# A change to a kernel

A Trainium2 kernel in Tile for eight cores. Each change is traced through the code before it is run; then its result is given, and at the end why.

## The inputs

From the reference program:

~~~python
kernel_name = 'mk_vit_tower_d1_tok_img1024_r4_7aa954'
~~~

The reference program's inputs, by name, type and shape, before any split over the cores:

~~~text
x: bfloat16 [64, 96, 96, 3]
L0_tok_W: bfloat16 [768, 256]
L0_attn_latent_w: bfloat16 [256, 72]
L0_attn_latent_b: bfloat16 [72]
L0_attn_Wd_w: bfloat16 [16, 256, 72]
L0_attn_Wd_b: bfloat16 [16, 72]
L0_attn_out_w: bfloat16 [1152, 256]
L0_attn_out_b: bfloat16 [256]
L0_ffn_w_gate: bfloat16 [1024, 256]
L0_ffn_w_up: bfloat16 [1024, 256]
L0_ffn_w_down: bfloat16 [256, 1024]
~~~

## The kernel

This version passes the check below.

~~~python
from contextlib import ExitStack
import ml_dtypes
import numpy as np
import concourse.bass as bass
from concourse import mybir
BF = mybir.dt.bfloat16
F16 = mybir.dt.float16
F32 = mybir.dt.float32
ALU = mybir.AluOpType
ACT = mybir.ActivationFunctionType
AX = mybir.AxisListType
T = 36
H, L, C, I = 16, 72, 256, 1024
CH = [(0, 3), (3, 3), (6, 2)]
MAGIC = 1536.0
GSC = 2.0 ** -10
EIGHT = ("core_a", "core_b", "hbm")
def input_shard_spec():
    return {
        "x": (EIGHT, None, None, None),
        "L0_ffn_w_gate": (EIGHT, None),
        "L0_ffn_w_up": (EIGHT, None),
        "L0_ffn_w_down": (None, EIGHT),
    }
def _const_np():
    m = np.zeros((128, 128 + 14 * T), np.float32)
    m[:, :128] = np.eye(128)
    mk = m[:, 128:].reshape(128, 14, T)
    s = np.arange(T)
    for p in range(128):
        for g in range(12):
            mk[p, g] = np.where(s <= 8 * (g % 4) + p // 16, 0.0, -1e30)
        for g in (12, 13):
            mk[p, g] = np.where(s <= 32 + (p % 64) // 16, 0.0, -1e30)
    return m.astype(ml_dtypes.bfloat16)
class Sched:
    LAT = {"PE": 200, "V": 170, "S": 170, "G": 170}
    WARM = 5100
    def __init__(self, engines, psum, fill):
        self.fill = fill
        self.engines = engines
        self.psum = psum
        self.ops = []
        self.chunk = 0
    def op(self, eng, cost, fn, r=(), w=(), alloc=None, at=0, lat=0, chunk=None):
        self.ops.append(dict(eng=eng, cost=cost, fn=fn, r=list(r), w=list(w), alloc=alloc, at=at, lat=lat, chunk=self.chunk if chunk is None else chunk, i=len(self.ops)))
    @staticmethod
    def cost(op, e):
        n, k = op["cost"] if isinstance(op["cost"], tuple) else (op["cost"], 1)
        if e == "PE":
            return n / 1.95
        if e == "V":
            return 70 + n / 0.96 / k
        if e == "S":
            return 70 + n / 1.2
        return 100 + n / 0.9
    def prepare(self):
        ops = self.ops
        writers, users = {}, {}
        for o in ops:
            o["deps"] = set()
            for k in o["r"]:
                assert k in writers, (k, o["i"])
                o["deps"].update(writers[k])
                users.setdefault(k, []).append(o["i"])
            for k in o["w"]:
                writers.setdefault(k, []).append(o["i"])
                users.setdefault(k, []).append(o["i"])
            o["deps"].discard(o["i"])
            o["c"] = {e: self.cost(o, e) for e in (("V", "S") if o["eng"] == "VS" else (o["eng"],))}
        self.users = users
        self.succ = succ = {o["i"]: [] for o in ops}
        for o in ops:
            for d in o["deps"]:
                succ[d].append(o["i"])
        self.tail = tail = {}
        for o in reversed(ops):
            e = min(o["c"], key=o["c"].get)
            tail[o["i"]] = o["c"][e] + self.LAT[e] + o["lat"] + max((tail[s] for s in succ[o["i"]]), default=0)
        banks = {o["alloc"][1] for o in ops if o["alloc"]}
        for o in ops:
            o["banks"] = [k for k in o["r"] if k in banks and o["eng"] != "PE"]
    def plan(self, prio, near=200):
        ops, users = self.ops, self.users
        held = {}
        free = {e: 0.0 for e in self.LAT}
        free["PE"] = 600.0
        done, out = {}, []
        slots = {t: [None] * n for t, n in self.psum.items()}
        turn = {t: 0 for t in self.psum}
        need = {o["i"]: len(o["deps"]) for o in ops}
        ready = {o["i"]: o["at"] for o in ops if not o["deps"]}
        while ready:
            cand = []
            for i, rd in ready.items():
                o = ops[i]
                if o["alloc"]:
                    tag = o["alloc"][0]
                    sl = slots[tag]
                    prev = sl[turn[tag] % len(sl)]
                    if prev is not None:
                        us = users[prev]
                        if any(u not in done for u in us):
                            continue
                        rd = max(rd, max(done[u] for u in us))
                for k in o["banks"]:
                    if k in held:
                        rd = max(rd, held[k] + 100)
                for e, c in o["c"].items():
                    st = rd if rd > free[e] else free[e]
                    if e == "PE" and st < self.WARM:
                        c *= 1.63
                    cand.append((st, st + c, prio[i], i, e))
            assert cand, "stuck"
            first = min(cand)[0] + near
            best = max((c for c in cand if c[0] <= first), key=lambda c: (c[2], -c[1], -c[3]))
            st, en, _, i, e = min((c for c in cand if c[3] == best[3]), key=lambda c: c[1])
            o = ops[i]
            if o["alloc"]:
                tag, key = o["alloc"]
                slots[tag][turn[tag] % len(slots[tag])] = key
                turn[tag] += 1
            for k in o["banks"]:
                held[k] = en
            free[e] = en
            done[i] = en + self.LAT[e] + o["lat"]
            out.append((st, en, i, e))
            del ready[i]
            for s in self.succ[i]:
                need[s] -= 1
                if not need[s]:
                    ready[s] = max([ops[s]["at"]] + [done[d] for d in ops[s]["deps"]])
        assert len(out) == len(ops), "stuck"
        return max(done.values()), out
    def default(self, bonus=8000):
        return [self.tail[o["i"]] + bonus * (2 - o["chunk"]) for o in self.ops]
    def emit(self, order):
        last = 600.0
        for st, en, i, e in order:
            if e == "PE":
                if last < self.WARM:
                    self.fill(int((min(st, self.WARM) - last) * 0.95 / 214))
                gap = st - max(last, self.WARM)
                if gap > 250:
                    self.fill(int((gap - 100) * 0.55 / 131))
                last = en
            self.ops[i]["fn"](self.engines[e])
def kernel(tc, ins, outs):
    nc = tc.nc
    x = ins["x"]
    out = outs[0]
    V, S, G, PE = nc.vector, nc.scalar, nc.gpsimd, nc.tensor
    with ExitStack() as ctx:
        big = ctx.enter_context(tc.sbuf_pool(name="big", bufs=1))
        p_tr = ctx.enter_context(tc.psum_pool(name="p_tr", bufs=2))
        p_g = ctx.enter_context(tc.psum_pool(name="p_g", bufs=4))
        p_w = ctx.enter_context(tc.psum_pool(name="p_w", bufs=1))
        p_s = ctx.enter_context(tc.psum_pool(name="p_s", bufs=1))
        ctx.enter_context(tc.manual_schedule())
        def sb(shape, dt, name):
            return big.tile(shape, dt, name=name)
        cidm = sb([128, 128 + 14 * T], BF, "cidm")
        idt = nc.inline_tensor(_const_np(), name="const_c")
        wsh = sb([128, 3, 256], BF, "wsh")
        bl = sb([32, L], BF, "bl")
        xs = sb([128, 3, 592], BF, "xs")
        wt = sb([128, 8, C], BF, "wt")
        lw = sb([128, 2, L], BF, "lw")
        wd = sb([128, H, 2, L], BF, "wd")
        obr = sb([128, C], BF, "obr")
        ow = sb([128, H, C], BF, "ow")
        zz = sb([128, 256], BF, "zz")
        xv = x.rearrange("b h w c -> (b h) (w c)").rearrange("(t p two) f -> p t (two f)", p=128, two=2)
        wv = ins["L0_tok_W"].rearrange("(p2 two qc) h -> two qc p2 h", two=2, qc=48)
        sync = nc.sync
        nc.scalar.preload_act_table_set("natural_log_exp_and_others")
        sync.dma_start(out=xs[:, 0, 0:576], in_=xv[:, 0])
        sync.dma_start(out=cidm[:, 0:128], in_=idt[:, 0:128])
        V.memset(zz[:], 0.0)
        V.memset(wt[32:64], 0.0)
        G.memset(wt[96:128], 0.0)
        V.memset(xs[:, :, 576:592], 0.0)
        V.memset(bl[:], 0.0)
        V.memset(obr[:], 0.0)
        V.memset(ow[64:128], 0.0)
        sync.dma_start(out=xs[:, 1, 0:576], in_=xv[:, 1])
        sync.dma_start(out=wt[0:48], in_=wv[0])
        sync.dma_start(out=wt[64:112], in_=wv[1])
        sync.dma_start(out=wsh[:, 0], in_=ins["L0_ffn_w_gate"][:, :])
        sync.dma_start(out=wsh[:, 1], in_=ins["L0_ffn_w_up"][:, :])
        sync.dma_start(out=wsh[:, 2].rearrange("p (k i) -> p k i", k=2), in_=ins["L0_ffn_w_down"].rearrange("(k p) i -> p k i", k=2))
        sync.dma_start(out=lw[:], in_=ins["L0_attn_latent_w"].rearrange("(p k) l -> p k l", k=2))
        sync.dma_start(out=xs[:, 2, 0:576], in_=xv[:, 2])
        for q in range(2):
            sync.dma_start(out=wd[:, 8 * q:8 * q + 8].rearrange("p h k l -> p h (k l)"),
                           in_=ins["L0_attn_Wd_w"][8 * q:8 * q + 8].rearrange("h (p k) l -> p h (k l)", k=2))
        sync.dma_start(out=bl[0:16], in_=ins["L0_attn_Wd_b"][:, :])
        sync.dma_start(out=bl[16:17], in_=ins["L0_attn_latent_b"].rearrange("(o l) -> o l", o=1))
        sync.dma_start(out=cidm[:, 128:], in_=idt[:, 128:])
        nc.sync.dma_start(out=ow[:L], in_=ins["L0_attn_out_w"].rearrange("(h l) c -> l h c", h=H))
        sync.dma_start(out=obr[0:1, :], in_=ins["L0_attn_out_b"].rearrange("(o l) -> o l", o=1))
        ident = cidm[:, 0:128]
        mask = cidm[:, 128:]
        identh = sb([128, 128], F16, "identh")
        onesf = sb([128, 128], F32, "onesf")
        e0 = sb([128, 128], BF, "e0")
        epsb = sb([128, 1], F32, "epsb")
        magb = sb([128, 1], F32, "magb")
        G.memset(epsb[:], 1e-5)
        G.memset(magb[:], -MAGIC)
        lne = sb([128, 1], F32, "lne")
        G.memset(lne[:], float(np.log(1e-5)))
        zTs = [sb([128, H, n * T], BF, f"zT{c}") for c, (i0, n) in enumerate(CH)]
        G.memset(onesf[:], 1.0)
        G.memset(e0[:], 0.0)
        G.memset(e0[0:1, :], 1.0)
        kvB, Ps = [], []
        for c, (i0, n) in enumerate(CH):
            kvB.append(sb([L, n, 192], BF, f"kvB{c}"))
            G.memset(kvB[c][:], 0.0)
        for c, (i0, n) in enumerate(CH):
            Ps.append(sb([128, 14 if n == 3 else 10, 64], BF, f"P{c}"))
            G.memset(Ps[c][:], 0.0)
        spare = p_w.tile([128, 512], F32, name="w")
        def fill(n):
            for i in range(n):
                PE.matmul(spare[:, 0:256], lhsT=zz[:, 0:128], rhs=zz[:], start=True, stop=True)
        sc = Sched({"PE": PE, "V": V, "S": S, "G": G}, {"tr": 2, "g": 4, "s": 1}, fill)
        op = sc.op
        pool = {"tr": p_tr, "g": p_g, "s": p_s}
        env = {}
        def copy(e, dst, src):
            if e is S:
                S.copy(dst, src)
            else:
                V.tensor_copy(dst, src)
        op("V", (128, 4), lambda e: V.tensor_copy(identh[:], ident), r=[], w=["identh"], at=3000)
        for c, (i0, n) in enumerate(CH):
            op("G", 1400, lambda e, c=c: G.memset(zTs[c][64:128], 0.0), w=[f"zT_{c}"], at=[6500, 8500, 12000][c])
        bT = sb([L, 8, H], BF, "bT")
        lbc = sb([L, 1], F32, "lbc")
        def f(e):
            env["pb"] = p_tr.tile([128, 1024], BF, name="tr")
            PE.transpose(env["pb"][:L, 0:32], bl[:], ident[:32, :32])
        op("PE", 64, f, w=["pb"], alloc=("tr", "pb"), at=10500)
        def f(e):
            V.tensor_copy(bT[:], env["pb"][:L, 0:16].unsqueeze(1).to_broadcast([L, 8, H]))
            V.tensor_copy(lbc[:], env["pb"][:L, 16:17])
        op("V", 220, f, r=["pb"], w=["bT", "lbc"])
        asum = sb([128, 3], F32, "asum")
        asums = sb([128, 8, 3], F32, "asums")
        op("V", 768, lambda e: V.tensor_reduce(out=asum[:], in_=wsh[:], axis=AX.X, op=ALU.add, apply_absolute_value=True), w=["asum"], at=5900, chunk=1)
        def f(e):
            with tc.collective(replica_groups=[list(range(8))], shared_outs=[asums[:]], sems=1) as cc:
                inc = cc.remote_dma_broadcast_einops(asums[:], asum[:], remote_sem=cc.sems[0], repeat="R p f -> S p R f")
                cc.wait_inc(cc.sems[0], inc, acquire=[asums[:]])
        op("G", 100, f, r=["asum"], w=["asums"], lat=3500)
        def f(e):
            env["pw"] = p_g.tile([128, 512], F32, name="g")
            PE.matmul(env["pw"][:, 0:24], lhsT=onesf[:], rhs=asums[:].rearrange("p r f -> p (r f)"), start=True, stop=True)
        op("PE", 256, f, r=["asums"], w=["pw"], alloc=("g", "pw"))
        mw = sb([128, 3], F32, "mw")
        rw = sb([128, 3], F32, "rw")
        K0 = sb([128, 1], F32, "K0")
        cdn = sb([128, 1], F32, "cdn")
        tq = sb([128, 3, 256], F16, "tq")
        tq2 = sb([128, 3, 256], F16, "tq2")
        tern = sb([128, 3, 256], BF, "tern")
        terns = sb([128, 8, 3, 256], BF, "terns")
        def f(e):
            V.tensor_reduce(out=mw[:], in_=env["pw"][:, 0:24].rearrange("p (r f) -> p f r", f=3), axis=AX.X, op=ALU.add)
            V.tensor_scalar(out=mw[:], in0=mw[:], scalar1=1.0 / (I * C), scalar2=1e-5, op0=ALU.mult, op1=ALU.max)
            V.reciprocal(rw[:], mw[:])
        op("V", 400, f, r=["pw"], w=["mw"], chunk=1)
        def f(e):
            for i in range(3):
                G.tensor_scalar(out=tq[:, i], in0=wsh[:, i], scalar1=rw[:, i:i + 1], scalar2=MAGIC, op0=ALU.mult, op1=ALU.add)
        op("G", 1200, f, r=["mw"], w=["tq"])
        op("V", (768, 4), lambda e: V.tensor_scalar(out=tq2[:], in0=tq[:], scalar1=MAGIC + 1.0, scalar2=MAGIC - 1.0, op0=ALU.min, op1=ALU.max), r=["tq"], w=["tq2"], chunk=1)
        def f(e):
            G.tensor_tensor(out=K0[:], in0=mw[:, 0:1], in1=mw[:, 0:1], op=ALU.mult)
            G.tensor_tensor(out=K0[:], in0=K0[:], in1=mw[:, 1:2], op=ALU.mult)
            G.tensor_scalar(out=K0[:], in0=K0[:], scalar1=2.0 ** 30 / 127.0 ** 3, scalar2=0.0, op0=ALU.mult, op1=ALU.add)
            G.tensor_scalar(out=cdn[:], in0=mw[:, 2:3], scalar1=1.0, scalar2=0.0, op0=ALU.mult, op1=ALU.add)
        op("G", 600, f, r=["mw"], w=["K0"])
        def f(e):
            env["ptw"] = p_tr.tile([128, 1024], F16, name="tr")
            for i in range(3):
                for k in range(2):
                    PE.transpose(env["ptw"][:, (2 * i + k) * 128:(2 * i + k + 1) * 128], tq2[:, i, 128 * k:128 * k + 128], identh[:])
        op("PE", 800, f, r=["tq2", "identh"], w=["ptw"], alloc=("tr", "ptw"))
        def f(e):
            d, s_ = tern[:].rearrange("p a b -> p (a b)"), env["ptw"][:, 0:768]
            if e is S:
                S.activation(d, s_, ACT.Identity, bias=magb[:])
            else:
                V.tensor_scalar(out=d, in0=s_, scalar1=-MAGIC, scalar2=None, op0=ALU.add)
        op("VS", 768, f, r=["ptw"], w=["tern"])
        def f(e):
            with tc.collective(replica_groups=[list(range(8))], shared_outs=[terns[:]], sems=1) as cc:
                inc = cc.remote_dma_broadcast_einops(terns[:].rearrange("p r a b -> p r (a b)"), tern[:].rearrange("p a b -> p (a b)"), remote_sem=cc.sems[0], repeat="R p f -> S p R f")
                cc.wait_inc(cc.sems[0], inc, acquire=[terns[:]])
        op("G", 100, f, r=["tern"], w=["terns"], lat=5500)
        xt = sb([128, 8, 48, 6], BF, "xt")
        xtf = xt[:].rearrange("q e g x -> q e (g x)")
        for t in range(3):
            def f(e, t=t):
                ps = env[f"px{t}"] = p_tr.tile([128, 1024], BF, name="tr")
                for px in range(6):
                    for k in range(2):
                        PE.transpose(ps[64 * k:64 * k + 64, px * 128:px * 128 + 128], xs[:, t, 288 * k + px * 48:288 * k + px * 48 + 64], ident)
            op("PE", 800, f, w=[f"px{t}"], alloc=("tr", f"px{t}"), chunk=[0, 0, 1][t], at=[2700, 3400, 6200][t])
            def f(e, t=t):
                src = env[f"px{t}"][:, 0:768].rearrange("q (x g e) -> q x g e", x=6, g=16)
                dst = xt[:, :, 16 * t:16 * t + 16, :].rearrange("q e g x -> q x g e")
                for hf in range(2):
                    copy(e, dst[:, 3 * hf:3 * hf + 3], src[:, 3 * hf:3 * hf + 3])
            op("VS", 840, f, r=[f"px{t}"], w=[f"xt{t}"], chunk=[0, 0, 1][t])
        xneed = [["xt0", "xt1"], ["xt1", "xt2"], ["xt2"]]
        of = [None] * 3
        ov = out.rearrange("(r b) t h -> r (b t) h", r=8)
        every = [sb([n * T, 8, C], BF, f"ev{c}") for c, (i0, n) in enumerate(CH)]
        def gather(c, i0, n):
            if "cc" not in env:
                env["cm"] = tc.collective(replica_groups=[list(range(8))], shared_outs=[e[:] for e in every], sems=3)
                env["cc"] = env["cm"].__enter__()
            cc = env["cc"]
            inc = cc.remote_dma_broadcast_einops(every[c][:], of[c][:n * T], remote_sem=cc.sems[c], repeat="R p f -> S p R f")
            cc.wait_inc(cc.sems[c], inc, acquire=[every[c][:]])
            nc.sync.dma_start(out=ov[:, i0 * T:(i0 + n) * T, :].rearrange("r p h -> p r h"), in_=every[c][:])
        for c, (i0, n) in enumerate(CH):
            sc.chunk = c
            _chunk(c, i0, n, locals())
        for c, (i0, n) in enumerate(CH):
            op("G", 200, lambda e, c=c, i0=i0, n=n: gather(c, i0, n), r=[f"of_{c}"], w=[f"out{c}"], lat=4000)
        sc.prepare()
        _, order = sc.plan(sc.default())
        sc.emit(order)
        if "cc" in env:
            env["cm"].__exit__(None, None, None)
def _chunk(c, i0, n, o):
    op, sb, env, copy = o["op"], o["sb"], o["env"], o["copy"]
    V, S, G, PE = o["V"], o["S"], o["G"], o["PE"]
    ident, identh, mask, e0, obr, epsb = o["ident"], o["identh"], o["mask"], o["e0"], o["obr"], o["epsb"]
    p_tr, p_g, p_s = o["p_tr"], o["p_g"], o["p_s"]
    terns, bT, lbc, wt, lw, wd, ow, xtf = o["terns"], o["bT"], o["lbc"], o["wt"], o["lw"], o["wd"], o["ow"], o["xtf"]
    K0, cdn, Ps, of = o["K0"], o["cdn"], o["Ps"], o["of"]
    kvB = o["kvB"][c]
    m = n * T
    t0 = i0 * T
    K = lambda s: f"{s}_{c}"
    ps = lambda s: env[K(s)]
    h0 = sb([128, C], F32, K("h0"))
    st = sb([128, 6], F32, K("st"))
    mv = sb([128, 2], F32, K("mv"))
    lnv = sb([128, 1], F32, K("lnv"))
    rstd = sb([128, 1], F32, K("rstd"))
    nn = sb([128, C], BF, K("nn"))
    nT = sb([128, 2, 128], BF, K("nT"))
    def f(e):
        p = env[K("tok")] = p_g.tile([128, 512], F32, name="g")
        for k in range(8):
            PE.matmul(p[:m, :C], lhsT=xtf[:, k, t0:t0 + m], rhs=wt[:, k, :], start=(k == 0), stop=(k == 7))
    op("PE", 8 * 256, f, r=o["xneed"][c], w=[K("tok")], alloc=("g", K("tok")), at=5100)
    def f(e):
        V.bn_stats(st[:m], ps("tok")[:m, :C])
        V.bn_aggr(mv[:m], st[:m])
    op("V", 445, f, r=[K("tok")], w=[K("mv")])
    op("S", 256, lambda e: S.copy(h0[:m], ps("tok")[:m, :C]), r=[K("tok"), K("mv")], w=[K("h0")])
    def f(e):
        S.activation(lnv[:m], mv[:m, 1:2], ACT.Ln, bias=epsb[:m])
        S.activation(rstd[:m], lnv[:m], ACT.Exp, scale=-0.5)
    op("S", 420, f, r=[K("mv")], w=[K("rstd")])
    op("V", 245, lambda e: V.tensor_scalar(out=nn[:m], in0=h0[:m], scalar1=mv[:m, 0:1], scalar2=rstd[:m, 0:1], op0=ALU.subtract, op1=ALU.mult),
       r=[K("h0"), K("rstd")], w=[K("nn")])
    def f(e):
        p = env[K("pn")] = p_tr.tile([128, 1024], BF, name="tr")
        nv = nn[:m].rearrange("t (p k) -> t k p", k=2)
        for k in range(2):
            PE.transpose(p[:, 128 * k:128 * k + m], nv[:, k], ident[:m, :m])
    op("PE", 2 * m, f, r=[K("nn")], w=[K("pn")], alloc=("tr", K("pn")))
    op("VS", (2 * m, 2), lambda e: copy(e, nT[:, :, :m], ps("pn")[:, 0:256].rearrange("p (k t) -> p k t", k=2)[:, :, :m]), r=[K("pn")], w=[K("nT")])
    kvz = sb([128, 2, n, L], BF, K("kvz"))
    def f(e):
        p = env[K("pkv")] = p_g.tile([128, 512], F32, name="g")
        for k in range(2):
            PE.matmul(p[:L, :m], lhsT=lw[:, k, :], rhs=nT[:, k, :m], start=(k == 0), stop=(k == 1))
    op("PE", 2 * m, f, r=[K("nT")], w=[K("pkv")], alloc=("g", K("pkv")), at=4500)
    def f(e):
        src = ps("pkv")[:L, :m].rearrange("l (i t) -> l i t", i=n)
        if e is S:
            S.activation(kvB[:, :, 64:100], src, ACT.Identity, bias=lbc[:, 0:1])
        else:
            V.tensor_scalar(out=kvB[:, :, 64:100], in0=src, scalar1=lbc[:, 0:1], scalar2=None, op0=ALU.add)
    op("VS", m + 70, f, r=[K("pkv"), "lbc"], w=[K("kvB")])
    def f(e):
        p = env[K("pkz")] = p_tr.tile([128, 1024], BF, name="tr")
        pv = p[:, 0:2 * n * L].rearrange("p (two i l) -> p two i l", two=2, i=n)
        for p_ in range(2):
            for a in range(n):
                PE.transpose(pv[:, p_, a], kvB[:, a, 64 * (1 - p_):64 * (1 - p_) + 128], ident[:L, :L])
    op("PE", 2 * n * L, f, r=[K("kvB")], w=[K("pkz")], alloc=("tr", K("pkz")))
    op("VS", (2 * n * L, 2), lambda e: copy(e, kvz[:].rearrange("p two i l -> p (two i l)"), ps("pkz")[:, 0:2 * n * L]), r=[K("pkz")], w=[K("kvz")])
    qT = sb([L, n * T, H], BF, K("qT"))
    for g in range(4):
        def f(e, g=g):
            p = env[K(f"pq{g}")] = p_g.tile([128, 512], F32, name="g")
            for j in range(4):
                for k in range(2):
                    PE.matmul(p[:L, j * m:(j + 1) * m], lhsT=wd[:, 4 * g + j, k, :], rhs=nT[:, k, :m], start=(k == 0), stop=(k == 1))
        op("PE", 8 * m, f, r=[K("nT")], w=[K(f"pq{g}")], alloc=("g", K(f"pq{g}")), at=[8600, 10200][g // 2])
        op("VS", 4 * m, lambda e, g=g: copy(e, qT[:, :, 4 * g:4 * g + 4].rearrange("l t h -> l h t"), ps(f"pq{g}")[:L, :4 * m].rearrange("l (h t) -> l h t", h=4)),
           r=[K(f"pq{g}")], w=[K("qT")])
    qTf = qT[:].rearrange("l t h -> l (t h)")
    ng = 14 if n == 3 else 9
    ngp = 14 if n == 3 else 10
    P = Ps[c]
    bTf = bT[:].rearrange("l t h -> l (t h)")
    def half(a):
        return 4 * n + a // 2, 64 * (a % 2)
    def f(e):
        p = env[K("S")] = p_s.tile([128, 512], F32, name="s")
        sv = p[:, :ng * T].rearrange("p (g s) -> p g s", g=ng)
        if n == 3:
            PE.matmul(p[:, :ng * T], lhsT=ident, rhs=mask, start=True, stop=False, skip_group_check=True)
        else:
            PE.matmul(p[:, :8 * T], lhsT=ident, rhs=mask[:, 0:8 * T], start=True, stop=False, skip_group_check=True)
            PE.matmul(p[:, 8 * T:9 * T], lhsT=ident, rhs=mask[:, 12 * T:13 * T], start=False, stop=False, skip_group_check=True)
        for a in range(n):
            kr = kvB[:, a, 64:100]
            PE.matmul(sv[:, 4 * a:4 * a + 4], lhsT=bTf, rhs=kr.unsqueeze(1).to_broadcast([L, 4, T]), start=False, stop=False, skip_group_check=True)
        for a in range(n):
            g, r0 = half(a)
            PE.matmul(sv[r0:r0 + 64, g], lhsT=bTf[:, 0:64], rhs=kvB[:, a, 64:100], start=False, stop=False, skip_group_check=True)
    op("PE", ng * T * 2 + 240, f, r=[K("kvB"), "bT"], w=[K("S")], alloc=("s", K("S")))
    def f(e):
        sv = ps("S")[:, :ng * T].rearrange("p (g s) -> p g s", g=ng)
        for a in range(n):
            for j in range(4):
                PE.matmul(sv[:, 4 * a + j], lhsT=qTf[:, a * 576 + 128 * j:a * 576 + 128 * j + 128], rhs=kvB[:, a, 64:100], start=False, stop=True, skip_group_check=True)
        for a in range(n):
            g, r0 = half(a)
            PE.matmul(sv[r0:r0 + 64, g], lhsT=qTf[:, a * 576 + 512:a * 576 + 576], rhs=kvB[:, a, 64:100], start=False, stop=True, skip_group_check=True)
    op("PE", 5 * n * 64 + 200, f, r=[K("qT"), K("S")], w=[K("S1")])
    nmx = sb([128, 14], BF, K("nmx"))
    ssum = sb([128, 14], F32, K("ssum"))
    rs = sb([128, 14], F32, K("rs"))
    def svw():
        return ps("S")[:, :ng * T].rearrange("p (g s) -> p g s", g=ng)
    op("V", ng * T, lambda e: V.tensor_reduce(out=nmx[:, :ng], in_=svw(), axis=AX.X, op=ALU.max, negate=True), r=[K("S1"), K("S")], w=[K("nmx")])
    op("PE", ng * T, lambda e: PE.matmul(svw(), lhsT=ident, rhs=nmx[:, :ng].unsqueeze(2).to_broadcast([128, ng, T]), start=False, stop=True, skip_group_check=True),
       r=[K("nmx"), K("S")], w=[K("S2")])
    op("S", ng * T, lambda e: S.activation(svw(), svw(), ACT.Exp, scale=0.25), r=[K("S2"), K("S")], w=[K("S3")])
    def f(e):
        V.tensor_reduce(out=ssum[:, :ng], in_=svw(), axis=AX.X, op=ALU.add)
        V.reciprocal(rs[:, :ng], ssum[:, :ng])
        V.tensor_tensor(out=P[:, :ng, 0:T], in0=svw(), in1=rs[:, :ng].unsqueeze(2).to_broadcast([128, ng, T]), op=ALU.mult)
    op("V", 2 * ng * T + 450, f, r=[K("S3"), K("S")], w=[K("P")])
    PT = sb([128, 7, 128], BF, K("PT"))
    np_ = ngp // 2
    def f(e):
        p = env[K("pP")] = p_tr.tile([128, 1024], BF, name="tr")
        for i in range(np_):
            PE.transpose(p[:, 128 * i:128 * i + 128], P[:, 2 * i:2 * i + 2, :].rearrange("p g s -> p (g s)"), ident)
    op("PE", np_ * 128, f, r=[K("P")], w=[K("pP")], alloc=("tr", K("pP")))
    PTf = PT[:].rearrange("p i r -> p (i r)")
    op("VS", (128 * np_, 2), lambda e: copy(e, PTf[:, :128 * np_], ps("pP")[:, :128 * np_]), r=[K("pP")], w=[K("PT")])
    zTf = o["zTs"][c]
    zT = zTf[:L]
    def f(e):
        p = env[K("psh")] = p_g.tile([128, 512], F32, name="g")
        for a in range(n):
            g = 4 * n + a // 2
            c0 = (g // 2) * 128 + 64 * (a % 2)
            PE.matmul(p[:L, 64 * a:64 * a + 64], lhsT=kvz[:, g % 2, a, :], rhs=PTf[:, c0:c0 + 64], start=True, stop=True)
    op("PE", n * 64, f, r=[K("PT"), K("kvz")], w=[K("psh")], alloc=("g", K("psh")))
    def f(e):
        copy(e, zT.rearrange("l h (a t) -> l a t h", a=n)[:, :, 32:36, :], ps("psh")[:L, 0:64 * n].rearrange("l (a t h) -> l a t h", a=n, h=H))
    op("VS", n * 64, f, r=[K("psh")], w=[K("zT")])
    for a in range(n):
        def f(e, a=a):
            p = env[K(f"py{a}")] = p_g.tile([128, 512], F32, name="g")
            pv = p[:L].rearrange("l (i two r) -> l two i r", i=2, two=2)
            for par in range(2):
                PE.matmul(pv[:, par], lhsT=kvz[:, par, a, :], rhs=PTf[:, 256 * a:256 * a + 256], start=True, stop=True)
        op("PE", 512, f, r=[K("PT"), K("kvz")], w=[K(f"py{a}")], alloc=("g", K(f"py{a}")))
        op("VS", 512, lambda e, a=a: copy(e, zT[:, :, a * T:a * T + 32].rearrange("l h t -> l t h"), ps(f"py{a}")[:L].rearrange("l (t h) -> l t h", h=H)),
           r=[K(f"py{a}")], w=[K("zT")])
    h1 = sb([128, C], F32, K("h1"))
    def f(e):
        p = env[K("po")] = p_g.tile([128, 512], F32, name="g")
        PE.matmul(p[:m, :C], lhsT=e0[:, :m], rhs=obr[:], start=True, stop=False)
        for h in range(H):
            PE.matmul(p[:m, :C], lhsT=zTf[:, h, :], rhs=ow[:, h, :], start=False, stop=(h == H - 1))
    op("PE", 17 * 256, f, r=[K("zT")], w=[K("po")], alloc=("g", K("po")), at=12500)
    op("V", 256, lambda e: V.tensor_tensor(out=h1[:m], in0=ps("po")[:m, :C], in1=h0[:m], op=ALU.add), r=[K("po"), K("h0")], w=[K("h1")])
    st2 = sb([128, 6], F32, K("st2"))
    mv2 = sb([128, 2], F32, K("mv2"))
    ln2 = sb([128, 1], F32, K("ln2"))
    rs2 = sb([128, 1], F32, K("rs2"))
    n2 = sb([128, C], F32, K("n2"))
    am = sb([128, 1], F32, K("am"))
    cx = sb([128, 1], F32, K("cx"))
    rx = sb([128, 1], F32, K("rx"))
    kk = sb([128, 1], F32, K("kk"))
    xq = sb([128, C], F16, K("xq"))
    xqT = sb([128, 2, 128], BF, K("xqT"))
    def f(e):
        V.bn_stats(st2[:m], h1[:m])
        V.bn_aggr(mv2[:m], st2[:m])
    op("V", 445, f, r=[K("h1")], w=[K("mv2")])
    def f(e):
        S.activation(ln2[:m], mv2[:m, 1:2], ACT.Ln, bias=epsb[:m])
        S.activation(rs2[:m], ln2[:m], ACT.Exp, scale=-0.5)
    op("S", 420, f, r=[K("mv2")], w=[K("rs2")])
    th = sb([128, 1], F32, K("th"))
    op("S", 140, lambda e: S.activation(th[:m], ln2[:m], ACT.Exp, scale=0.5, bias=o["lne"][:m]), r=[K("rs2")], w=[K("th")])
    def f(e):
        if e is S:
            S.activation(n2[:m], h1[:m], ACT.Identity, scale=-1.0, bias=mv2[:m, 0:1])
        else:
            e.tensor_scalar(out=n2[:m], in0=h1[:m], scalar1=-1.0, scalar2=mv2[:m, 0:1], op0=ALU.mult, op1=ALU.add)
    op("VS", (270, 1.5), f, r=[K("mv2"), K("h1")], w=[K("n2")])
    op("V", 260, lambda e: V.tensor_reduce(out=am[:m], in_=n2[:m], axis=AX.X, op=ALU.max, apply_absolute_value=True), r=[K("n2")], w=[K("am")])
    def f(e):
        V.tensor_scalar(out=rx[:m], in0=am[:m], scalar1=th[:m, 0:1], scalar2=-1.0 / 127.0, op0=ALU.max, op1=ALU.mult)
        V.reciprocal(rx[:m], rx[:m])
        V.tensor_scalar(out=xq[:m], in0=n2[:m], scalar1=rx[:m, 0:1], scalar2=MAGIC, op0=ALU.mult, op1=ALU.add)
    op("V", 256 + 370, f, r=[K("am"), K("th")], w=[K("xq")])
    k5 = sb([128, 1], F32, K("k5"))
    kc = sb([128, 1], F32, K("kc"))
    t2 = sb([128, 1], F32, K("t2"))
    def f(e):
        G.tensor_scalar(out=cx[:m], in0=am[:m], scalar1=rs2[:m, 0:1], scalar2=1e-5, op0=ALU.mult, op1=ALU.max)
        G.tensor_tensor(out=kk[:m], in0=cx[:m], in1=cx[:m], op=ALU.mult)
        G.tensor_tensor(out=cx[:m], in0=cx[:m], in1=K0[:m], op=ALU.mult)
        G.tensor_tensor(out=kk[:m], in0=kk[:m], in1=cx[:m], op=ALU.mult)
        G.tensor_scalar(out=k5[:m], in0=kk[:m], scalar1=1e5, scalar2=0.0, op0=ALU.mult, op1=ALU.add)
        G.tensor_tensor(out=kc[:m], in0=kk[:m], in1=cdn[:m], op=ALU.mult)
    op("G", 1200, f, r=[K("am"), K("rs2"), "K0"], w=[K("kk")])
    op("V", 30, lambda e: V.reciprocal(t2[:m], k5[:m]), r=[K("kk")], w=[K("t2")])
    def f(e):
        p = env[K("pxq")] = p_tr.tile([128, 1024], F16, name="tr")
        for k in range(2):
            PE.transpose(p[:, 128 * k:128 * k + m], xq[:m, 128 * k:128 * k + 128], identh[:m, :m])
    op("PE", 2 * m, f, r=[K("xq"), "identh"], w=[K("pxq")], alloc=("tr", K("pxq")))
    op("V", (2 * m, 2), lambda e: V.tensor_scalar(out=xqT[:, :, :m], in0=ps("pxq")[:, 0:256].rearrange("p (k t) -> p k t", k=2)[:, :, :m], scalar1=-MAGIC, scalar2=127.0, op0=ALU.add, op1=ALU.min),
       r=[K("pxq")], w=[K("xqT")])
    ab = sb([128, I], F32, K("ab"))
    ub = sb([128, I], F16, K("ub"))
    bb = sb([128, I], F16, K("bb"))
    hb = sb([128, I], F16, K("hb"))
    for q in range(2):
        cs = slice(512 * q, 512 * q + 512)
        for w in range(2):
            def f(e, q=q, w=w):
                p = env[K(f"gu{q}{w}")] = p_g.tile([128, 512], F32, name="g")
                for k in range(2):
                    PE.matmul(p[:m], lhsT=xqT[:, k, :m], rhs=terns[:, 4 * q:4 * q + 4, w, 128 * k:128 * k + 128], start=(k == 0), stop=(k == 1))
            op("PE", 1024, f, r=[K("xqT"), "terns"], w=[K(f"gu{q}{w}")], alloc=("g", K(f"gu{q}{w}")))
        op("S", 512, lambda e, q=q, cs=cs: S.activation(ab[:m, cs], ps(f"gu{q}0")[:m], ACT.Relu, scale=GSC), r=[K(f"gu{q}0")], w=[K(f"ab{q}")])
        op("S", 540, lambda e, cs=cs: S.activation(bb[:m, cs], ab[:m, cs], ACT.Square), r=[K(f"ab{q}")], w=[K(f"bb{q}")])
        op("S", 512, lambda e, q=q, cs=cs: S.activation(ub[:m, cs], ps(f"gu{q}1")[:m], ACT.Copy, scale=GSC), r=[K(f"gu{q}1")], w=[K(f"ub{q}")])
        op("V", (512, 2), lambda e, cs=cs: V.tensor_tensor(out=hb[:m, cs], in0=ub[:m, cs], in1=bb[:m, cs], op=ALU.mult), r=[K(f"ub{q}"), K(f"bb{q}")], w=[K(f"hb{q}")])
    hm = sb([128, 2], F32, K("hm"))
    rt = sb([128, 1], F32, K("rt"))
    dd = sb([128, 1], F32, K("dd"))
    od = sb([128, 1], F32, K("od"))
    hq = sb([128, I], F16, K("hq"))
    hqT = sb([128, 8, 128], BF, K("hqT"))
    for q in range(2):
        op("V", 512, lambda e, q=q: V.tensor_reduce(out=hm[:m, q:q + 1], in_=hb[:m, 512 * q:512 * q + 512], axis=AX.X, op=ALU.max, apply_absolute_value=True), r=[K(f"hb{q}")], w=[K(f"hm{q}")])
    op("V", 30, lambda e: V.tensor_scalar(out=hm[:m, 0:1], in0=hm[:m, 0:1], scalar1=t2[:m, 0:1], scalar2=None, op0=ALU.max), r=[K("hm0"), K("t2")], w=[K("hmt")])
    def f(e):
        V.tensor_scalar(out=dd[:m], in0=hm[:m, 1:2], scalar1=hm[:m, 0:1], scalar2=1.0 / 127.0, op0=ALU.max, op1=ALU.mult)
        V.reciprocal(rt[:m], dd[:m])
        V.tensor_scalar(out=hq[:m], in0=hb[:m], scalar1=rt[:m, 0:1], scalar2=MAGIC, op0=ALU.mult, op1=ALU.add)
    op("V", 755, f, r=[K("hmt"), K("hm1"), K("hb0"), K("hb1")], w=[K("hq")])
    op("S", 140, lambda e: S.activation(od[:m], dd[:m], ACT.Identity, scale=kc[:m]), r=[K("hq"), K("kk")], w=[K("od")])
    def f(e):
        p = env[K("phq")] = p_tr.tile([128, 1024], F16, name="tr")
        for k in range(8):
            PE.transpose(p[:, 128 * k:128 * k + m], hq[:m, 128 * k:128 * k + 128], identh[:m, :m])
    op("PE", 8 * m, f, r=[K("hq"), "identh"], w=[K("phq")], alloc=("tr", K("phq")))
    for q in range(2):
        op("V", (4 * m, 2), lambda e, q=q: V.tensor_scalar(out=hqT[:, 4 * q:4 * q + 4, :m], in0=ps("phq")[:].rearrange("p (k t) -> p k t", k=8)[:, 4 * q:4 * q + 4, :m], scalar1=-MAGIC, scalar2=127.0, op0=ALU.add, op1=ALU.min),
           r=[K("phq")], w=[K(f"hqT{q}")])
    ofc = of[c] = sb([128, C], BF, K("of"))
    def f(e):
        p = env[K("pd")] = p_g.tile([128, 512], F32, name="g")
        for k in range(4):
            PE.matmul(p[:m, :C], lhsT=hqT[:, k, :m], rhs=terns[:, k, 2], start=(k == 0), stop=False)
    op("PE", 4 * 256, f, r=[K("hqT0"), "terns"], w=[K("pd")], alloc=("g", K("pd")))
    def f(e):
        for k in range(4, 8):
            PE.matmul(ps("pd")[:m, :C], lhsT=hqT[:, k, :m], rhs=terns[:, k, 2], start=False, stop=(k == 7))
    op("PE", 4 * 256, f, r=[K("hqT1"), K("pd")], w=[K("pd")])
    op("V", 315, lambda e: V.scalar_tensor_tensor(out=ofc[:m], in0=ps("pd")[:m, :C], scalar=od[:m, 0:1], in1=h1[:m], op0=ALU.mult, op1=ALU.add),
       r=[K("pd"), K("od"), K("h1")], w=[K("of")])
~~~

## The check

Each version is built for the chip and then run in the instruction-level simulator with its race detector on. The run must end, and the outputs must be finite and agree with the reference within bounds. A version can fail by a data race, a semaphore race, a deadlock, NaN or inf, wrong values, a read of memory that it has not written, or a refusal by the build. The simulator fills memory that was never written with NaN and refuses most reads of bytes that still belong to an earlier tile. Tile gives a tile its slot at its first write; tiles of one tag take their slots in the order in which the code first writes them, while other ready work may be reordered; a deadlock over slots is found when the kernel is built.

## Change 1, to the kernel above

~~~diff
--- before.py
+++ after.py
@@ -23,18 +23,14 @@
         "L0_ffn_w_down": (None, EIGHT),
     }
 def _const_np():
-    m = np.zeros((128, 128 + 14 * T), np.float32)
+    m = np.zeros((128, 128 + T * H + T), np.float32)
     m[:, :128] = np.eye(128)
-    mk = m[:, 128:].reshape(128, 14, T)
-    s = np.arange(T)
-    for p in range(128):
-        for g in range(12):
-            mk[p, g] = np.where(s <= 8 * (g % 4) + p // 16, 0.0, -1e30)
-        for g in (12, 13):
-            mk[p, g] = np.where(s <= 32 + (p % 64) // 16, 0.0, -1e30)
+    key, query = np.arange(T)[:, None], np.arange(T)[None, :]
+    m[:T, 128:128 + T * H] = np.repeat(np.where(key <= query, 0.0, -1e30), H, axis=1)
+    m[:T, 128 + T * H:] = np.eye(T)
     return m.astype(ml_dtypes.bfloat16)
 class Sched:
-    LAT = {"PE": 200, "V": 170, "S": 170, "G": 170}
+    LAT = {"PE": 200, "V": 170, "S": 170, "G": 170, "D": 0}
     WARM = 5100
     def __init__(self, engines, psum, fill):
         self.fill = fill
@@ -53,7 +49,7 @@
             return 70 + n / 0.96 / k
         if e == "S":
             return 70 + n / 1.2
-        return 100 + n / 0.9
+        return 100 + n / 0.9 if e == "G" else n
     def prepare(self):
         ops = self.ops
         writers, users = {}, {}
@@ -144,7 +140,8 @@
                 if gap > 250:
                     self.fill(int((gap - 100) * 0.55 / 131))
                 last = en
-            self.ops[i]["fn"](self.engines[e])
+            if e != "D":
+                self.ops[i]["fn"](self.engines[e])
 def kernel(tc, ins, outs):
     nc = tc.nc
     x = ins["x"]
@@ -159,7 +156,7 @@
         ctx.enter_context(tc.manual_schedule())
         def sb(shape, dt, name):
             return big.tile(shape, dt, name=name)
-        cidm = sb([128, 128 + 14 * T], BF, "cidm")
+        cidm = sb([128, 128], BF, "cidm")
         idt = nc.inline_tensor(_const_np(), name="const_c")
         wsh = sb([128, 3, 256], BF, "wsh")
         bl = sb([32, L], BF, "bl")
@@ -181,7 +178,6 @@
         G.memset(wt[96:128], 0.0)
         V.memset(xs[:, :, 576:592], 0.0)
         V.memset(bl[:], 0.0)
-        V.memset(obr[:], 0.0)
         V.memset(ow[64:128], 0.0)
         sync.dma_start(out=xs[:, 1, 0:576], in_=xv[:, 1])
         sync.dma_start(out=wt[0:48], in_=wv[0])
@@ -196,14 +192,16 @@
                            in_=ins["L0_attn_Wd_w"][8 * q:8 * q + 8].rearrange("h (p k) l -> p h (k l)", k=2))
         sync.dma_start(out=bl[0:16], in_=ins["L0_attn_Wd_b"][:, :])
         sync.dma_start(out=bl[16:17], in_=ins["L0_attn_latent_b"].rearrange("(o l) -> o l", o=1))
-        sync.dma_start(out=cidm[:, 128:], in_=idt[:, 128:])
+        kvA = sb([L + T, 8, 192], BF, "kvA")
+        qTA = sb([L + T, 8 * T, H], BF, "qTA")
+        G.memset(kvA[:], 0.0)
+        sync.dma_start(out=kvA[L:L + T, :, 64:100], in_=idt[0:T, 128 + T * H:].unsqueeze(1).to_broadcast([T, 8, T]))
+        sync.dma_start(out=qTA[L:L + T].rearrange("s (i t) h -> s i (t h)", i=8), in_=idt[0:T, 128:128 + T * H].unsqueeze(1).to_broadcast([T, 8, T * H]))
         nc.sync.dma_start(out=ow[:L], in_=ins["L0_attn_out_w"].rearrange("(h l) c -> l h c", h=H))
-        sync.dma_start(out=obr[0:1, :], in_=ins["L0_attn_out_b"].rearrange("(o l) -> o l", o=1))
+        sync.dma_start(out=obr[:], in_=ins["L0_attn_out_b"].rearrange("(o l) -> o l", o=1).to_broadcast([128, C]))
         ident = cidm[:, 0:128]
-        mask = cidm[:, 128:]
         identh = sb([128, 128], F16, "identh")
         onesf = sb([128, 128], F32, "onesf")
-        e0 = sb([128, 128], BF, "e0")
         epsb = sb([128, 1], F32, "epsb")
         magb = sb([128, 1], F32, "magb")
         G.memset(epsb[:], 1e-5)
@@ -212,12 +210,7 @@
         G.memset(lne[:], float(np.log(1e-5)))
         zTs = [sb([128, H, n * T], BF, f"zT{c}") for c, (i0, n) in enumerate(CH)]
         G.memset(onesf[:], 1.0)
-        G.memset(e0[:], 0.0)
-        G.memset(e0[0:1, :], 1.0)
-        kvB, Ps = [], []
-        for c, (i0, n) in enumerate(CH):
-            kvB.append(sb([L, n, 192], BF, f"kvB{c}"))
-            G.memset(kvB[c][:], 0.0)
+        Ps = []
         for c, (i0, n) in enumerate(CH):
             Ps.append(sb([128, 14 if n == 3 else 10, 64], BF, f"P{c}"))
             G.memset(Ps[c][:], 0.0)
@@ -332,7 +325,9 @@
             sc.chunk = c
             _chunk(c, i0, n, locals())
         for c, (i0, n) in enumerate(CH):
-            op("G", 200, lambda e, c=c, i0=i0, n=n: gather(c, i0, n), r=[f"of_{c}"], w=[f"out{c}"], lat=4000)
+            op("G", 200, lambda e, c=c, i0=i0, n=n: gather(c, i0, n), r=[f"of_{c}"], w=[f"bc{c}"], lat=400)
+            op("D", 410 * n, None, r=[f"bc{c}"], w=[f"ev{c}"], lat=1500)
+            op("D", 440 * n, None, r=[f"ev{c}"], w=[f"out{c}"], lat=1900)
         sc.prepare()
         _, order = sc.plan(sc.default())
         sc.emit(order)
@@ -341,11 +336,12 @@
 def _chunk(c, i0, n, o):
     op, sb, env, copy = o["op"], o["sb"], o["env"], o["copy"]
     V, S, G, PE = o["V"], o["S"], o["G"], o["PE"]
-    ident, identh, mask, e0, obr, epsb = o["ident"], o["identh"], o["mask"], o["e0"], o["obr"], o["epsb"]
+    ident, identh, epsb = o["ident"], o["identh"], o["epsb"]
     p_tr, p_g, p_s = o["p_tr"], o["p_g"], o["p_s"]
     terns, bT, lbc, wt, lw, wd, ow, xtf = o["terns"], o["bT"], o["lbc"], o["wt"], o["lw"], o["wd"], o["ow"], o["xtf"]
     K0, cdn, Ps, of = o["K0"], o["cdn"], o["Ps"], o["of"]
-    kvB = o["kvB"][c]
+    kvX = o["kvA"][:, i0:i0 + n]
+    kvB = kvX[:L]
     m = n * T
     t0 = i0 * T
     K = lambda s: f"{s}_{c}"
@@ -401,7 +397,8 @@
                 PE.transpose(pv[:, p_, a], kvB[:, a, 64 * (1 - p_):64 * (1 - p_) + 128], ident[:L, :L])
     op("PE", 2 * n * L, f, r=[K("kvB")], w=[K("pkz")], alloc=("tr", K("pkz")))
     op("VS", (2 * n * L, 2), lambda e: copy(e, kvz[:].rearrange("p two i l -> p (two i l)"), ps("pkz")[:, 0:2 * n * L]), r=[K("pkz")], w=[K("kvz")])
-    qT = sb([L, n * T, H], BF, K("qT"))
+    qX = o["qTA"][:, i0 * T:(i0 + n) * T]
+    qT = qX[:L]
     for g in range(4):
         def f(e, g=g):
             p = env[K(f"pq{g}")] = p_g.tile([128, 512], F32, name="g")
@@ -411,7 +408,7 @@
         op("PE", 8 * m, f, r=[K("nT")], w=[K(f"pq{g}")], alloc=("g", K(f"pq{g}")), at=[8600, 10200][g // 2])
         op("VS", 4 * m, lambda e, g=g: copy(e, qT[:, :, 4 * g:4 * g + 4].rearrange("l t h -> l h t"), ps(f"pq{g}")[:L, :4 * m].rearrange("l (h t) -> l h t", h=4)),
            r=[K(f"pq{g}")], w=[K("qT")])
-    qTf = qT[:].rearrange("l t h -> l (t h)")
+    qTf = qX.rearrange("l t h -> l (t h)")
     ng = 14 if n == 3 else 9
     ngp = 14 if n == 3 else 10
     P = Ps[c]
@@ -421,27 +418,22 @@
     def f(e):
         p = env[K("S")] = p_s.tile([128, 512], F32, name="s")
         sv = p[:, :ng * T].rearrange("p (g s) -> p g s", g=ng)
-        if n == 3:
-            PE.matmul(p[:, :ng * T], lhsT=ident, rhs=mask, start=True, stop=False, skip_group_check=True)
-        else:
-            PE.matmul(p[:, :8 * T], lhsT=ident, rhs=mask[:, 0:8 * T], start=True, stop=False, skip_group_check=True)
-            PE.matmul(p[:, 8 * T:9 * T], lhsT=ident, rhs=mask[:, 12 * T:13 * T], start=False, stop=False, skip_group_check=True)
         for a in range(n):
             kr = kvB[:, a, 64:100]
-            PE.matmul(sv[:, 4 * a:4 * a + 4], lhsT=bTf, rhs=kr.unsqueeze(1).to_broadcast([L, 4, T]), start=False, stop=False, skip_group_check=True)
+            PE.matmul(sv[:, 4 * a:4 * a + 4], lhsT=bTf, rhs=kr.unsqueeze(1).to_broadcast([L, 4, T]), start=(a == 0), stop=False, skip_group_check=True)
         for a in range(n):
             g, r0 = half(a)
             PE.matmul(sv[r0:r0 + 64, g], lhsT=bTf[:, 0:64], rhs=kvB[:, a, 64:100], start=False, stop=False, skip_group_check=True)
-    op("PE", ng * T * 2 + 240, f, r=[K("kvB"), "bT"], w=[K("S")], alloc=("s", K("S")))
+    op("PE", ng * T + 120, f, r=[K("kvB"), "bT"], w=[K("S")], alloc=("s", K("S")))
     def f(e):
         sv = ps("S")[:, :ng * T].rearrange("p (g s) -> p g s", g=ng)
         for a in range(n):
             for j in range(4):
-                PE.matmul(sv[:, 4 * a + j], lhsT=qTf[:, a * 576 + 128 * j:a * 576 + 128 * j + 128], rhs=kvB[:, a, 64:100], start=False, stop=True, skip_group_check=True)
+                PE.matmul(sv[:, 4 * a + j], lhsT=qTf[:, a * 576 + 128 * j:a * 576 + 128 * j + 128], rhs=kvX[:, a, 64:100], start=False, stop=True, skip_group_check=True)
         for a in range(n):
             g, r0 = half(a)
-            PE.matmul(sv[r0:r0 + 64, g], lhsT=qTf[:, a * 576 + 512:a * 576 + 576], rhs=kvB[:, a, 64:100], start=False, stop=True, skip_group_check=True)
-    op("PE", 5 * n * 64 + 200, f, r=[K("qT"), K("S")], w=[K("S1")])
+            PE.matmul(sv[r0:r0 + 64, g], lhsT=qTf[:, a * 576 + 512:a * 576 + 576], rhs=kvX[:, a, 64:100], start=False, stop=True, skip_group_check=True)
+    op("PE", 5 * n * 64 + 200, f, r=[K("qT"), K("S")], w=[K("S1")], at=13000)
     nmx = sb([128, 14], BF, K("nmx"))
     ssum = sb([128, 14], F32, K("ssum"))
     rs = sb([128, 14], F32, K("rs"))
@@ -487,13 +479,14 @@
         op("VS", 512, lambda e, a=a: copy(e, zT[:, :, a * T:a * T + 32].rearrange("l h t -> l t h"), ps(f"py{a}")[:L].rearrange("l (t h) -> l t h", h=H)),
            r=[K(f"py{a}")], w=[K("zT")])
     h1 = sb([128, C], F32, K("h1"))
+    h0b = sb([128, C], F32, K("h0b"))
+    op("G", 540, lambda e: G.tensor_tensor(out=h0b[:m], in0=h0[:m], in1=o["obr"][:m], op=ALU.add), r=[K("h0")], w=[K("h0b")], at=14000)
     def f(e):
         p = env[K("po")] = p_g.tile([128, 512], F32, name="g")
-        PE.matmul(p[:m, :C], lhsT=e0[:, :m], rhs=obr[:], start=True, stop=False)
         for h in range(H):
-            PE.matmul(p[:m, :C], lhsT=zTf[:, h, :], rhs=ow[:, h, :], start=False, stop=(h == H - 1))
-    op("PE", 17 * 256, f, r=[K("zT")], w=[K("po")], alloc=("g", K("po")), at=12500)
-    op("V", 256, lambda e: V.tensor_tensor(out=h1[:m], in0=ps("po")[:m, :C], in1=h0[:m], op=ALU.add), r=[K("po"), K("h0")], w=[K("h1")])
+            PE.matmul(p[:m, :C], lhsT=zTf[:, h, :], rhs=ow[:, h, :], start=(h == 0), stop=(h == H - 1))
+    op("PE", 16 * 256, f, r=[K("zT")], w=[K("po")], alloc=("g", K("po")), at=12500)
+    op("V", 256, lambda e: V.tensor_tensor(out=h1[:m], in0=ps("po")[:m, :C], in1=h0b[:m], op=ALU.add), r=[K("po"), K("h0b")], w=[K("h1")])
     st2 = sb([128, 6], F32, K("st2"))
     mv2 = sb([128, 2], F32, K("mv2"))
     ln2 = sb([128, 1], F32, K("ln2"))
~~~

### Trace

1. The hunks in order.
 - `_const_np`: 740 columns: identity, a [36, 576] causal mask at 128:704, a 36x36 identity at 704:740.
 - `LAT`, `cost`, `emit`: planner-only engine "D", never emitted.
 - `cidm` shrinks to [128, 128]; the `obr` memset goes.
 - New `kvA` [108, 8, 192] and `qTA` [108, 288, 16] get constant rows 72..107 by DMA; `obr` is broadcast to 128 partitions; `mask`, `e0` and the `kvB{c}` tiles go.
 - Each gather op is followed by two "D" ops.
 - `_chunk`: `kvX`/`kvB` and `qX`/`qT` become views; tag "s" loses its mask matmuls and takes `start=(a == 0)`; the q·k matmuls contract over 108 rows.
 - `h0b = h0 + obr` on G replaces the bias matmul; `h1` reads `h0b`.

2. Constants. `np.repeat(..., H, axis=1)` turns key x query (36x36) into 36x576 with column `t*16 + h`. This is the layout of `qTA`, whose free dims are t then h. The slice `128:128 + T * H` is 128:704, width 576, and `128 + T * H:` is 704:740, width 36. Shapes agree, and bf16 holds -1e30.

3. Does the mask arrive through the matmul? Row 72+s of `qTA` holds mask[s, (t,h)], and row 72+s of `kvA` in columns 64:100 holds eye[s, :]. The extra product is the sum over s' of mask[s', (t,h)]·eye[s', s] = mask[s, (t,h)]. For a=0, j=0 the columns 0:128 are t 0..7; for a=1, j=2 the start is 576+256=832, which is t 16..23 of image 1; for a=2 the half starts at 1152+512=1664, ending at 1728 = 108·16. The mask is added once per written element, and the bias matmuls use only the 72-row `kvB`, so it is not doubled.

4. Who writes rows 72..107 before the read? `G.memset(kvA[:], 0.0)` precedes the DMA to `kvA[L:L + T, :, 64:100]` in the code, and Tile tracks that overlap. `qTA[L:L + T]` is filled by its own DMA, and rows 0..71 by the four `qT` copies, which are deps of S1 through `K("qT")`. Starting a DMA at partition 72 does not put a compute engine at that start. Source dims [36, 8, 36] and [36, 8, 576] match the destinations, whose elements are named once each. These operands are covered.

5. `kvz` transposes read `kvB[:, a, 64 * (1 - p_):...+128]`, i.e. 64:192 or 0:128 over 72 rows. Columns 0:64 and 100:192 come from the memset, and 64:100 from the copy, so the identity rows stay out of V.

6. Scheduler. `free` is built from `LAT`, so "D" has a clock; its cost is `n`; `emit` skips its None function before `self.engines[e]` is evaluated. `bc{c}`, `ev{c}` and `out{c}` each have a writer appended before their reader. `prepare` therefore completes, and semaphores of the gather are untouched.

7. `h0b`: G reads `h0` and `obr`, both SBUF, which GpSimd may read. `obr` is now written in all 128 rows by DMA. The `po` group starts at h=0 and stops at h=15, 16 trips, and the bias arrives by addition. Sound in value and legality.

8. Tag "s" with the written bits. The first matmul, a=0, has start=True, covering groups 0..3 on 128 partitions. The Trainium skill's PSUM page says that `first_mm` clears bits of the whole bank in the written quadrants, and a later matmul without it overwrites where the bit is clear. a=1 (groups 4..7) and a=2 (groups 8..11) thus overwrite; the q·k matmuls then add. The missing start on those is closed.

9. Does every element that the mask matmul used to write still have a writer? The removed line `PE.matmul(p[:, :ng * T], lhsT=ident, rhs=mask, start=True...)` wrote all 128 partitions of 14·36=504 columns. The remaining writers of the late groups go through `half(a)`: `4 * n + a // 2, 64 * (a % 2)`. For n=3:
 - a=0: group 12, rows 0..63.
 - a=1: group 12, rows 64..127.
 - a=2: group 13, rows 0..63.
 There is no a=3. Group 13, rows 64..127, columns 468..503, is written neither by the bias matmuls nor by S1, which uses the same `half`. For n=2, ng=9: a=0 and a=1 fill both halves of group 8, so chunk 2 has full coverage.

10. Is the hole read? `V.tensor_reduce(out=nmx[:, :ng], in_=svw(), ...)` takes all 128 partitions and ng=14 groups, so for chunks 0 and 1 it reads rows 64..127 of group 13. Pool `p_s` has one slot, and the pools take 2+4+1+1=8 banks, so no other tag lends bytes to that bank. The first n=3 tile there reads bytes with no write: neither `fill` (in `p_w`) nor any memset touches them. If chunk 2 or the other n=3 chunk used the bank earlier, nothing in this tile writes those bytes either; chunk 2 only writes columns up to 324.

11. Would the hole be harmless padding? No: the NaN goes into `nmx[64:128, 13]`, and the next matmul with `lhsT=ident` sums 0·NaN over the contraction, spoiling group 13 on every partition, including the real rows 0..63 for t 32..35 of a=2. The bad read itself comes earlier, at the reduce.

12. Space: `kvA` 3072 B and `qTA` 9216 B equal the three removed `kvB` and three removed `qT` tiles; `h0b` adds 3072 B, while the mask (1008 B) and `e0` (256 B) leave. Growth is small.

13. Weighing. The riskiest-looking additions, the partition-72 rows and the start flags, are covered by steps 4 and 8. The certain fault is the lost initialisation of group 13's upper half, met on every schedule at the first n=3 `nmx` reduce. The forecast is a read of PSUM never written, with NaN as its consequence.

Verdict before the run: it reads memory that it has not written, or goes out of bounds (chance of passing: 4 in 100).

### Result

The version read memory that it had not written, or went out of bounds.

~~~text
concourse.bass_interp.WorkerFailure: Worker process crashed during simulation: 1 (exit code 1), 2 (exit code 1), 3 (exit code 1), 4 (exit code 1), 5 (exit code 1), 6 (exit code 1), 7 (exit code 1), 8 (exit code 1)
Worker 1 raised RuntimeError: Attempt to read data for psum tensor s_493 (id: 18) accessed memory that's partially uninitialized
(The other workers' errors are in this exception's `raised`, and on stderr.)
~~~

## Trying a fix

Steps 9 and 10 found this fault: psum tensor `s_493` is a tag "s" tile, partially uninitialized in group 13, rows 64..127, where the `nmx` reduce reads it. The repair must write that half finitely; one bias-style matmul there retains the mask's removal.

~~~diff
--- before.py
+++ after.py
@@ -425,4 +425,6 @@
             g, r0 = half(a)
             PE.matmul(sv[r0:r0 + 64, g], lhsT=bTf[:, 0:64], rhs=kvB[:, a, 64:100], start=False, stop=False, skip_group_check=True)
+        if n == 3:
+            PE.matmul(sv[64:128, 13], lhsT=bTf[:, 0:64], rhs=kvB[:, 0, 64:100], start=False, stop=False, skip_group_check=True)
     op("PE", ng * T + 120, f, r=[K("kvB"), "bT"], w=[K("S")], alloc=("s", K("S")))
     def f(e):
~~~

The a=0 start clears the bits in all four quadrants, so the added matmul overwrites 64 rows by 36 columns with finite scores. All 504 columns then have a writer. Softmax of these spare rows is finite, and their transposed columns meet only `PTf` columns that no image's `psh` matmul takes. No space or semaphore is added. A numeric fault in the folded mask or in `h0b` could still have been hidden, but both trace correctly. Chance of passing: 91 in 100.

The patched version passed the check.

The run confirms that the added matmul removes the refused read; the patched version was not run on a chip. The patch cures the fault, at one small matmul per n = 3 chunk. The forecast's "`PTf` columns that no image's `psh` matmul takes" is false: `psh` for a=1 takes 832:896. The filler stays harmless because it lies in rows 64..99 of those columns and meets the zero rows 64..127 of `kvz[:, 0, 1, :]`.

## Why change 1 failed

The deciding rule is the check's refusal of unwritten bytes, seen in the message; the coverage comes from the code. The removed `PE.matmul(p[:, :ng * T], lhsT=ident, rhs=mask, start=True, ...)` protected the passing kernel, since it wrote every row and column that the reduce takes.

On a chip (not run) the bytes are whatever PSUM held. Moderate finite leftovers stay in the unused rows, as the identity matmul multiplies them by 0 elsewhere. Finite ones so large that the Exp overflows or gives only zeros would put NaN into `P[64:128, 13]`, which the `psh` matmul for a=1 multiplies by 0, and that product is NaN too. A NaN or inf in `nmx[64:128, 13]` would reach the real rows 0..63 of group 13, so harm depends on earlier contents.

The trace in hindsight. Step 9 decided it, by listing the `half(a)` targets against the 504 columns; step 10 found the first read.
Step 6 is false in a detail: "`bc{c}`, `ev{c}` and `out{c}` each have a writer appended before their reader". `out{c}` has no reader; only `bc{c}` and `ev{c}` do, and `prepare` still completes.
The recounts hold: 740 columns, 3072 and 9216 B, 8 banks, 324 columns. The patched version keeps the partition-72 rows, the `start=(a == 0)` flags and the "D" ops, so the check accepts those. The message does not show the NaN spread of step 11; the run stops at the read. No step rested on left-out lines.

To carry over. When a full-width matmul that initialises a PSUM tile is removed, list the partitions and columns that the remaining matmuls write for every n, odd ones included, and compare them with the whole-tile reads that follow.
